# A change to a kernel

A Trainium2 kernel in raw Bass. Each change is traced through the code before it is run; then its result is given, and at the end why.

## The inputs

From the reference program:

~~~python
kernel_name = 'mk_perceiver_d1_seqx_r2_a6c956'
~~~

The reference program's inputs, by name, type and shape:

~~~text
x: float32 [8, 64, 512]
ctx_1024: float32 [8, 1601, 512]
L0_xattn_Wq: float32 [512, 512]
L0_xattn_bq: float32 [512]
L0_xattn_Wk: float32 [512, 512]
L0_xattn_bk: float32 [512]
L0_xattn_Wv: float32 [512, 512]
L0_xattn_bv: float32 [512]
L0_xattn_ln_gamma: float32 [512]
L0_xattn_ln_beta: float32 [512]
L0_attn_q_weight: float32 [512, 16, 32]
L0_attn_v_weight: float32 [512, 16, 32]
L0_attn_out_w: float32 [512, 512]
L0_attn_out_b: float32 [512]
L0_ffn_w_q: float32 [512, 512]
L0_ffn_w_k: float32 [512, 512]
L0_ffn_w_gate: float32 [512, 64]
L0_ffn_value_experts: float32 [8, 8, 512, 64]
L0_ffn_output_experts: float32 [8, 8, 64, 512]
~~~

## The kernel

This version passes the check below. Parts that the changes do not touch are left out, as marked.

~~~python
from contextlib import ExitStack
from math import sqrt
import concourse.bass as bass
from concourse import mybir
F32 = mybir.dt.float32
F32R = mybir.dt.float32r
BF16 = mybir.dt.bfloat16
ALU = mybir.AluOpType
ACT = mybir.ActivationFunctionType
AX_X = mybir.AxisListType.X
P = 128
MASKED = -1e30
LN_EPS = 1e-5
def perceiver_block(nc, a, out):
    B, S, D = a["x"].shape
    T = a["ctx_1024"].shape[1]
    N = B * S
    KC = D // P
    NT = N // P
    ROWS = 4
    CH = T // (P * ROWS)
    REM = T - CH * P * ROWS
    NSLOT = CH * ROWS + 1
    H1 = 16
    D1 = D // H1
    H2 = 8
    D2 = D // H2
    NE = 8
    NG = S // 16
    INV1 = 1.0 / sqrt(D1)
    SCALE2 = float(D2) ** -0.5
    NADD = NSLOT - 1
    SUMMED = [ROWS * c + ROWS - 1 for c in range(CH)] + [NADD]
    assert (N, D, KC, NT, CH, NG) == (512, 512, 4, 4, 3, 4) and 0 < REM < P
    with ExitStack() as ctx:
        def sb(name, shape, dt=F32):
            return ctx.enter_context(nc.sbuf_tensor(name, shape, dt))
        def sem(name):
            return ctx.enter_context(nc.semaphore(name))
        raw = sb("raw", [P, NSLOT, D])
        hi = sb("hi", [P, NSLOT, D], F32R)
        lo = sb("lo", [P, NSLOT, D], F32R)
        xres = sb("xres", [P, NT, D])
        xn = sb("xn", [P, NT, D])
        qT = sb("qT", [P, KC, N])
        g32 = sb("g32", [P, KC, D])
        mb = sb("mb", [P, KC, D])
        wk = sb("wk", [P, KC, D])
        kv = sb("kv", [P, B, D])
# ... lines 50 to 69 left out
        expo = sb("expo", [P, NT])
        stats = sb("stats", [P, NT, 6])
        mv = sb("mv", [P, NT, 2])
        vareps = sb("vareps", [P, NT])
        rstd = sb("rstd", [P, NT])
# ... lines 75 to 85 left out
        vv = sxf[:, 0:NG * H1 * (D1 + 1)].rearrange("p (g h e) -> p g h e", g=NG, h=H1)
# ... lines 87 to 95 left out
        bank = [ctx.enter_context(nc.psum_tensor(f"bank{n}", [P, 512], F32)) for n in range(8)]
        ld_x, ld_qv, ld_wq, ld_wv, ld_wk, ld_par = (sem(s) for s in ("ld_x", "ld_qv", "ld_wq", "ld_wv", "ld_wk", "ld_par"))
        ld_ctx = [sem(f"ld_ctx{c}") for c in range(CH + 1)]
        ld_wv2, ld_rows, ld_bvrow, ld_wg = (sem(s) for s in ("ld_wv2", "ld_rows", "ld_bvrow", "ld_wg"))
        ld_w = [sem("ld_w0"), sem("ld_w1")]
        consts, bfconst = sem("consts"), sem("bfconst")
        c_mm, c_done = sem("c_mm"), sem("c_done")
        s_stats, s_aggr, s_var, s_rstd, s_norm = (sem(s) for s in ("s_stats", "s_aggr", "s_var", "s_rstd", "s_norm"))
        xT_mm, xT_hi, xT_lo = sem("xT_mm"), sem("xT_hi"), sem("xT_lo")
        w_hi, w_lo = sem("w_hi"), sem("w_lo")
        q_mm, q_done = sem("q_mm"), sem("q_done")
        ctx_hi, ctx_lo, ctx_sum, sum_out = (sem(s) for s in ("ctx_hi", "ctx_lo", "ctx_sum", "sum_out"))
        gram_mm, g_act, g_dve, gt_mm, gh_done, gl_done = (sem(s) for s in ("gram_mm", "g_act", "g_dve", "gt_mm", "gh_done", "gl_done"))
        m_mm, m_done, kv_mm, kv_done = (sem(s) for s in ("m_mm", "m_done", "kv_mm", "kv_done"))
        s_mm, s_done, r_mm, rk_done, rv_done, r2_mm, r2_tmp, r2_done = (
            sem(s) for s in ("s_mm", "s_done", "r_mm", "rk_done", "rv_done", "r2_mm", "r2_tmp", "r2_done"))
        att_mm, y_done, xb_done, z_done, x1_done, ob_done = (
            sem(s) for s in ("att_mm", "y_done", "xb_done", "z_done", "x1_done", "ob_done"))
        qq_done, qq_hi, qq_lo, vv_mm, vv_done, vv_one = (sem(s) for s in ("qq_done", "qq_hi", "qq_lo", "vv_mm", "vv_done", "vv_one"))
        lg_mm, mx_done, nm_done, e_done, eT_mm, eT_done, pv_mm, rz_done, pv_done = (
            sem(s) for s in ("lg_mm", "mx_done", "nm_done", "e_done", "eT_mm", "eT_done", "pv_mm", "rz_done", "pv_done"))
        pT_mm, pT_hi, pT_lo, op_mm, x2_done = (sem(s) for s in ("pT_mm", "pT_hi", "pT_lo", "op_mm", "x2_done"))
# ... lines 118 to 125 left out
        def blocks(w):
            return w.rearrange("(k p) n -> p k n", p=P)
        def half(h):
            return slice(4 * h, 4 * h + 4)
        def chunk(c):
            return (slice(ROWS * c, ROWS * c + ROWS), P) if c < CH else (slice(CH * ROWS, CH * ROWS + 1), REM)
        def gram_cols(m):
            return min(m, KC - 2) * P
        def three(pe, dst, wh, wl, xh, xl, first, last):
            pe.matmul(dst, wh, xh, start=first, stop=False)
            pe.matmul(dst, wh, xl, start=False, stop=False)
            return pe.matmul(dst, wl, xh, start=False, stop=last)
        @block.sync
        def _(sp):
# ... lines 140 to 149 left out
            def load_ctx(b, c):
                r, k = chunk(c)
                if c < CH:
                    src = a["ctx_1024"][b, c * P * ROWS:(c + 1) * P * ROWS, :].rearrange("(p r) d -> p r d", r=ROWS)
                else:
                    src = a["ctx_1024"][b, CH * P * ROWS:T, :].rearrange("p (r d) -> p r d", r=1)
                sp.dma_start(raw[0:k, r, :], src).then_inc(ld_ctx[c], 16)
# ... lines 157 to 202 left out
            for i in range(NT):
                sp.wait_ge(fin, i + 1)
                sp.dma_start(outv[:, i, :], xres[:, i, :]).then_inc(st_out, 16)
            sp.wait_ge(st_out, 16 * NT)
        @block.gpsimd
        def _(pool):
# ... lines 209 to 213 left out
            pool.memset(ones[:, :], 1.0).then_inc(consts, 1)
            pool.memset(expo[:, :], -0.5).then_inc(consts, 1)
            pool.memset(neghalf[:, :].bitcast(F32), -0.5).then_inc(consts, 1)
            tie4 = tie[:, :].rearrange("p (g e) -> p g e", e=NE)
# ... lines 218 to 223 left out
            hm = headmask[:, :].rearrange("p (h d) -> p h d", d=D1)
            pool.affine_select(out=hm, in_=hm, compare_op=ALU.is_ge, fill=0.0, base=0,
                               pattern=[[-D1, 4], [0, D1]], channel_multiplier=1).then_inc(consts, 1)
            pool.wait_ge(consts, 11 + NE)
            pool.affine_select(out=hm, in_=hm, compare_op=ALU.is_ge, fill=0.0, base=D1 - 1,
                               pattern=[[D1, 4], [0, D1]], channel_multiplier=-1).then_inc(consts, 1)
            def rstd_of(n):
                pool.wait_ge(s_var, n)
                pool.tensor_tensor(rstd[:, :], vareps[:, :], expo[:, :], ALU.pow).then_inc(s_rstd, 1)
            rstd_of(1)
            pm = posmask[:, :].rearrange("p (s q) -> p s q", q=16)
            for t in range(P // 16):
                for k in ((-1, 1) if t else (1,)):
                    n = 2 * t - (1 if k < 0 else 0)
                    if n:
                        pool.wait_ge(bfconst, n)
# ... lines 240 to 244 left out
                               pattern=[[0, 4], [-1, S]], channel_multiplier=1).then_inc(bfconst, 1)
            pool.affine_select(out=cz[:, :, 0, :], in_=cz[:, :, 0, :], compare_op=ALU.is_ge, fill=MASKED, base=0,
                               pattern=[[0, 4], [-1, S]], channel_multiplier=1).then_inc(bfconst, 1)
            pool.wait_ge(bfconst, n0 + 2)
            pool.affine_select(out=cz[:, :, 0, :], in_=cz[:, :, 0, :], compare_op=ALU.is_ge, fill=MASKED, base=S - 1,
                               pattern=[[0, 4], [0, S]], channel_multiplier=-1).then_inc(bfconst, 1)
            pool.wait_ge(s_norm, NT)
            pool.wait_ge(ld_par, 80)
            for i in range(NT):
                pool.tensor_tensor(xres[:, i, :], xres[:, i, :], beta[:, :], ALU.add).then_inc(xb_done, 1)
            def sums(b, first):
                n = 0
                for t in range(1, NSLOT):
                    c, k = (t // ROWS, P) if t < CH * ROWS else (CH, REM)
                    if t % ROWS == 0 or t == 1:
                        pool.wait_ge(ld_ctx[c], b * 16 + 16)
                    if t > 1:
                        pool.wait_ge(ctx_sum, b * NADD + n)
                    elif not first:
                        pool.wait_ge(sum_out, b)
                    if t in SUMMED:
                        pool.wait_ge(ctx_lo, b * 4 + c + 1)
                    pool.tensor_tensor(psum_tmp[0:k, :], (raw[:, 0, :] if t == 1 else psum_tmp[0:k, :]), raw[0:k, t, :],
                                       ALU.add).then_inc(ctx_sum, 1)
                    n += 1
            sums(0, True)
            with pool.Fori(1, B) as b:
                sums(b, False)
            rstd_of(2)
            rstd_of(3)
            pool.wait_ge(x1_done, NT)
            pool.wait_ge(s_norm, 3 * NT)
            for i in range(NT):
                pool.tensor_tensor(xres[:, i, :], xres[:, i, :], out_b[:, :], ALU.add).then_inc(ob_done, 1)
            pool.wait_ge(r2_mm, B)
            pool.memset(vv[:, :, :, D1:D1 + 1], 1.0).then_inc(vv_one, 1)
            pool.wait_ge(r2_mm, B)
            pool.wait_ge(ld_rows, 48)
            pool.memset(wg_raw[:, :, H2 * NE:P], 0.0).then_inc(wg_hi_done, 1)
            rstd_of(4)
            pool.wait_ge(pv_mm, H1)
            pool.memset(vals[:, :, :, :], 0.0).then_inc(v_zero, 1)
            pool.wait_ge(v_zero, 1)
            pool.memset(vals[:, :, :, D2:D2 + 1], 1.0).then_inc(v_zero, 1)
            def add_values(e):
                for i in range(NT):
                    pool.wait_ge(v_gated, e * NT + i + 1)
                    v = vals[:, i, :, 0:D2]
                    pool.tensor_tensor(v, v, tmp[:, i % 2, :].rearrange("p (h k) -> p h k", k=D2), ALU.add).then_inc(v_added, 1)
            with pool.Fori(0, NE) as e:
                add_values(e)
        @block.scalar
        def _(act):
            def xT_high(n):
                for k in range(KC):
                    act.wait_ge(xT_mm, KC * n + k + 1)
                    act.activation(gh[:, k, :], bank[k][:, :], ACT.Copy).then_inc(xT_hi, 1)
            act.wait_ge(ld_wq, 16)
            act.activation(hi[:, half(1), :], raw[:, half(1), :], ACT.Copy).then_inc(w_hi, 1)
            act.wait_ge(ld_wv, 16)
            act.activation(wvh[:, :, :], raw[:, half(2), :], ACT.Copy).then_inc(w_hi, 1)
            xT_high(0)
            def ctx_high(b, c, first):
                r, k = chunk(c)
                act.wait_ge(ld_ctx[c], b * 16 + 16)
                if not first:
                    act.wait_ge(gram_mm, b * 4 + c - 3)
                act.activation(hi[0:k, r, :], raw[0:k, r, :], ACT.Copy).then_inc(ctx_hi, 1)
            def g_high(b, first):
                act.wait_ge(gram_mm, b * 4 + 4)
                if not first:
                    act.wait_ge(gl_done, b * 5)
                    act.wait_ge(gt_mm, b)
                act.activation(g32[:, 0, :], bank[0][:, :], ACT.Copy).then_inc(g_act, 1)
                act.activation(g32[:, 1, P:D], bank[1][:, P:D], ACT.Copy).then_inc(g_act, 1)
            def gh_high(b, first):
                if first:
                    act.wait_ge(q_mm, KC)
                else:
                    act.wait_ge(m_mm, b * 4)
                act.wait_ge(g_act, b * 2 + 2)
                act.wait_ge(g_dve, b + 1)
                act.activation(gh[:, 0, :], g32[:, 0, :], ACT.Copy).then_inc(gh_done, 1)
                act.activation(gh[:, 1, P:D], g32[:, 1, P:D], ACT.Copy).then_inc(gh_done, 1)
                act.activation(gh[:, 2:4, 2 * P:D], g32[:, 2:4, 2 * P:D], ACT.Copy).then_inc(gh_done, 1)
                act.wait_ge(gt_mm, b + 1)
                act.activation(gh[:, 1:4, 0:P], bank[3][:, 0:3 * P].rearrange("p (m n) -> p m n", n=P), ACT.Copy).then_inc(gh_done, 1)
                act.activation(gh[:, 2:4, P:2 * P], bank[4][:, 0:2 * P].rearrange("p (m n) -> p m n", n=P), ACT.Copy).then_inc(gh_done, 1)
            def m_copy(b):
                for m in range(KC):
                    act.wait_ge(m_mm, b * 4 + m + 1)
                    act.activation(mb[:, m, :], bank[5 + m % 2][:, :], ACT.Copy).then_inc(m_done, 1)
            ctx_high(0, 0, True)
            for c in range(1, 4):
# ... lines 339 to 350 left out
                gh_high(b, False)
            for c in range(1, 4):
                ctx_high(B - 1, c, False)
            g_high(B - 1, False)
            m_copy(B - 2)
            gh_high(B - 1, False)
            m_copy(B - 1)
            act.wait_ge(s_mm, 1)
            act.activation(scol[:, :, :], bank[0][:, 0:KC * B].rearrange("p (k b) -> p k b", b=B), ACT.Copy).then_inc(s_done, 1)
            act.wait_ge(r_mm, 1)
            act.activation(rk, bank[1][0:B, :], ACT.Copy).then_inc(rk_done, 1)
            def w_high(n, slot, count):
                act.wait_ge(ld_w[slot], 16 * count)
                act.activation(hi[:, half(slot), :], raw[:, half(slot), :], ACT.Copy).then_inc(w_hi, 1)
            w_high(W_Q1, 0, 1)
            w_high(W_OUT, 1, 1)
            xT_high(1)
            def regroup(t):
                return t.rearrange("p (g t q) -> p t g q", t=P // 16, q=16)
            for k in range(KC):
                act.wait_ge(q_mm, KC + k + 1)
                act.activation(regroup(qT[:, k, :]), bank[4 + k][:, :].rearrange("p (t g q) -> p t g q", g=NG, q=16),
                               ACT.Copy).then_inc(q_done, 1)
            for k in range(KC):
                act.wait_ge(q_done, KC + k + 1)
                act.activation(xn[:, k, :], qT[:, k, :], ACT.Square).then_inc(qq_done, 1)
            for k in range(KC):
                act.wait_ge(qq_done, k + 1)
                act.activation(wvh[:, k, :], xn[:, k, :], ACT.Copy).then_inc(qq_hi, 1)
            for g in range(NG):
                act.wait_ge(vv_mm, g + 1)
                act.activation(vv[:, g, :, 0:D1], bank[g][:, :].rearrange("p (h e) -> p h e", e=D1), ACT.Copy).then_inc(vv_done, 1)
            def exps(u, scale):
                act.wait_ge(nm_done, u + 1)
                if u >= 2:
                    act.wait_ge(eT_mm, u - 1)
                for s in range(4):
                    act.activation(ering[:, u % 2, s * P:(s + 1) * P], bank[u % 2][:, s * P:(s + 1) * P], ACT.Exp,
                                   bias=negmax[:, u % 2, s:s + 1], scale=scale).then_inc(e_done, 1)
# ... lines 390 to 392 left out
            for k in range(KC):
                act.wait_ge(pT_mm, k + 1)
                act.activation(wvh[:, k, :].rearrange("p (t g q) -> p g t q", g=NG, q=16),
                               bank[k][:, :].rearrange("p (g t q) -> p g t q", g=NG, q=16), ACT.Copy).then_inc(pT_hi, 1)
            act.wait_ge(op_mm, NT)
            w_high(W_K2, 1, 2)
            act.wait_ge(ld_wg, 16)
            act.wait_ge(wg_hi_done, 1)
            act.activation(wg_hi, wg_raw, ACT.Copy).then_inc(wg_hi_done, 1)
            xT_high(2)
            for k in range(KC):
                act.wait_ge(q_mm, 2 * KC + k + 1)
                act.activation(qT[:, k, :], bank[4 + k][:, :], ACT.Copy, scale=SCALE2).then_inc(q_done, 1)
            act.wait_ge(gl_mm, 1)
            act.activation(gateT[0:H2 * NE, :], bank[4][0:H2 * NE, :], ACT.Copy).then_inc(gT_done, 1)
            act.wait_ge(gl2_mm, 1)
            act.activation(gates, bank[5][:, 0:NT * H2 * NE], ACT.Exp, scale=-1.0).then_inc(ge_done, 1)
# ... lines 410 to 413 left out
            def expert_high(slot, count, used):
                act.wait_ge(ld_w[slot], count)
                act.wait_ge(used[0], used[1])
                act.activation(hi[:, half(slot), :], raw[:, half(slot), :], ACT.Copy).then_inc(w_hi, 1)
# ... lines 418 to 422 left out
            def oT_high(e, buf):
                for k in range(KC):
                    act.wait_ge(oT_mm, e * 4 + k + 1)
                    act.activation(buf[:, k, :], bank[4 + k][:, :], ACT.Copy).then_inc(oT_hi, 1)
            oT_high(0, wvh)
            oT_high(1, gh)
            with act.Fori(0, NE // 2 - 1) as j:
                e = j * 2 + 1
                for s, buf in ((0, wvh), (1, gh)):
                    act.wait_ge(out_mm, e + s)
                    act.wait_ge(ld_w[s], e * 8 + 120)
                    act.activation(hi[:, half(s), :], raw[:, half(s), :], ACT.Copy).then_inc(w_hi, 1)
                    oT_high(e + (s + 1), buf)
        @block.tensor
        def _(pe):
            pe.wait_ge(ld_qv, 32)
            for c in range(KC):
                for k in range(KC):
                    cols = slice(c * P, (c + 1) * P)
                    mm = pe.matmul(bank[7][:, cols], raw[:, k, cols], g32[:, k, cols], start=(k == 0), stop=(k == KC - 1))
            mm.then_inc(c_mm, 1)
            def transposes(n):
                for k in range(KC):
                    for i in range(NT):
                        pe.wait_ge(s_norm, NT * (0, 2, 3)[n] + i + 1)
                        mm = pe.transpose(bank[k][:, i * P:(i + 1) * P], xn[:, i, k * P:(k + 1) * P], ident[:, :])
                    mm.then_inc(xT_mm, 1)
            def project(slot, banks, done, width=P, slot_hi=None):
                for c in range(KC):
                    for k in range(KC):
                        cols = slice(c * P, (c + 1) * P)
                        mm = three(pe, bank[banks + c][:, :], hi[:, 4 * slot + k, cols], lo[:, 4 * slot + k, cols],
                                   gh[:, k, :], gl[:, k, :], k == 0, k == KC - 1)
                    mm.then_inc(done, 1)
            pe.wait_ge(consts, 12 + NE)
            transposes(0)
            pe.wait_ge(xT_lo, KC)
            pe.wait_ge(w_lo, 1)
            pe.wait_ge(c_done, 1)
            project(1, 4, q_mm)
            def gram(b, first):
                for c in range(CH + 1):
                    r, kk = chunk(c)
                    pe.wait_ge(ctx_lo, b * 4 + c + 1)
                    if c == 0 and not first:
                        pe.wait_ge(g_act, b * 2)
                        pe.wait_ge(g_dve, b)
                    for t in range(r.start, r.stop):
                        start, stop = t == 0, t == NSLOT - 1
                        for m in range(KC):
                            n0 = gram_cols(m)
                            dst = bank[m][:, n0:D] if m < 2 else bank[2][:, (m - 2) * 2 * P:(m - 1) * 2 * P]
                            rows = slice(m * P, (m + 1) * P)
                            wh, wl = hi[0:kk, t, rows], lo[0:kk, t, rows]
                            xh, xl = hi[0:kk, t, n0:D], lo[0:kk, t, n0:D]
                            pe.matmul(dst, wh, xh, start=start and m < 3, stop=False, skip_group_check=m > 1)
                            pe.matmul(dst, wh, xl, start=False, stop=False, skip_group_check=m > 1)
                            mm = pe.matmul(dst, wl, xh, start=False, stop=stop, skip_group_check=m > 1)
                    mm.then_inc(gram_mm, 1)
            def g_transposes(b, first):
                pe.wait_ge(g_act, b * 2 + 2)
                pe.wait_ge(g_dve, b + 1)
                if first:
                    pe.wait_ge(q_done, KC)
                else:
                    pe.wait_ge(gl_done, b * 5)
                for n in range(1, KC):
                    pe.transpose(bank[3][:, (n - 1) * P:n * P], g32[:, 0, n * P:(n + 1) * P], ident[:, :])
                for n in range(2, KC):
                    mm = pe.transpose(bank[4][:, (n - 2) * P:(n - 1) * P], g32[:, 1, n * P:(n + 1) * P], ident[:, :])
                mm.then_inc(gt_mm, 1)
            def kv_of(b, first):
                pe.wait_ge(gl_done, b * 5 + 5)
                if first:
                    pe.wait_ge(w_lo, 2)
                    pe.wait_ge(q_done, KC)
                    pe.wait_ge(ld_wk, 16)
                for m in range(KC):
                    if not (first and m < 2):
                        pe.wait_ge(m_done, b * 4 + m - 1)
                    for k in range(KC):
                        rows = slice(m * P, (m + 1) * P)
                        mm = three(pe, bank[5 + m % 2][:, :], gh[:, k, rows], gl[:, k, rows], wvh[:, k, :], wvl[:, k, :],
                                   k == 0, k == KC - 1)
                    mm.then_inc(m_mm, 1)
                pe.wait_ge(m_done, b * 4 + 4)
                if not first:
                    pe.wait_ge(kv_done, b)
                for c in range(KC):
                    for k in range(KC):
                        cols = slice(c * P, (c + 1) * P)
                        mm = pe.matmul(bank[7][:, cols], wk[:, k, cols], mb[:, k, cols], start=(k == 0), stop=(k == KC - 1))
                mm.then_inc(kv_mm, 1)
            gram(0, True)
            g_transposes(0, True)
            gram(1, False)
            kv_of(0, True)
            g_transposes(1, False)
            with pe.Fori(2, B) as b:
                gram(b, False)
                kv_of(b - 1, False)
                g_transposes(b, False)
            kv_of(B - 1, False)
            pe.wait_ge(sum_out, B)
            for b in range(B):
                for k in range(KC):
                    mm = pe.matmul(bank[0][:, k * B + b:k * B + b + 1], sx[:, b, k * P:(k + 1) * P], ones[:, :], start=True, stop=True)
            mm.then_inc(s_mm, 1)
            pe.wait_ge(s_done, 1)
            for n, w in ((1, wk), (2, g32)):
                if n == 2:
                    pe.wait_ge(ld_wv2, 16)
                for k in range(KC):
                    mm = pe.matmul(bank[n][0:B, :], scol[:, k, :], w[:, k, :], start=(k == 0), stop=(k == KC - 1))
                mm.then_inc(r_mm, 1)
            def rank2(b):
                if b == 0:
                    pe.wait_ge(ld_rows, 48)
                    pe.wait_ge(ld_bvrow, 16)
                if b >= 2:
                    pe.wait_ge(r2_tmp, b - 1)
                for c in range(KC):
                    cols = slice(c * P, (c + 1) * P)
                    mm = pe.matmul(bank[3 + b % 2][:, cols], a2[:, b, cols], b2[:, b, cols], start=True, stop=True)
                mm.then_inc(r2_mm, 1)
            def attend(i):
                if i == 2:
                    pe.wait_ge(kv_done, B)
                for b in (2 * i, 2 * i + 1):
                    pe.wait_ge(r2_done, b + 1)
                    for c in range(KC):
                        cols = slice(c * P, (c + 1) * P)
                        p0 = S * (b % 2)
                        mm = pe.matmul(bank[(5, 6, 7, 0)[i]][p0:p0 + S, cols], qT[:, c, b * S:(b + 1) * S], kv[:, b, cols],
                                       start=True, stop=True)
                mm.then_inc(att_mm, 1)
            for b in range(B):
                rank2(b)
                if b >= 3 and b % 2:
                    attend((b - 3) // 2)
            attend(NT - 1)
            transposes(1)
            pe.wait_ge(w_lo, 3)
            pe.wait_ge(xT_lo, 2 * KC)
            project(0, 4, q_mm)
            for g in range(NG):
                for c in range(KC):
                    pe.wait_ge(q_done, KC + c + 1)
                    mm = pe.matmul(bank[g][:, c * P:(c + 1) * P], qT[:, c, g * P:(g + 1) * P], cb[:, c, :], start=True, stop=True)
                mm.then_inc(vv_mm, 1)
            def logits_1(u):
                c, j = u // 4, slice(D1 * (u % 4), D1 * (u % 4) + D1)
                s = bank[u % 2]
                if u == 0:
                    pe.wait_ge(bfconst, 2 * (P // 16) + 2)
                    pe.wait_ge(vv_done, NG)
                if u < 2 or u % 4 == 0:
                    pe.wait_ge(qq_lo, c + 1)
# ... lines 581 to 589 left out
            def transpose_e(u):
                pe.wait_ge(e_done, 4 * (u + 1))
                if u >= 2:
                    pe.wait_ge(eT_done, u - 1)
                for s in range(4):
                    mm = pe.transpose(bank[2 + u % 2][:, s * P:(s + 1) * P], ering[:, u % 2, s * P:(s + 1) * P], ident[:, :])
                mm.then_inc(eT_mm, 1)
            def weigh(u, eT, values, d):
                pe.wait_ge(eT_done, min(u, H1 + 7) + 1)
                if u >= 2:
                    pe.wait_ge(pv_done, u - 1)
                for s in range(4):
                    mm = pe.matmul(bank[4 + u % 2][:, s * (d + 1):(s + 1) * (d + 1)], eT[:, s * P:(s + 1) * P], values(s),
                                   start=True, stop=True)
                mm.then_inc(pv_mm, 1)
# ... lines 605 to 686 left out
            def gated_T(e):
                pe.wait_ge(og_done, e * NT + NT)
                for k in range(KC):
                    if not isinstance(e, int) or e:
                        pe.wait_ge(oT_lo, e * 4 + k - 3)
                    for i in range(NT):
                        mm = pe.transpose(bank[4 + k][:, i * P:(i + 1) * P], xn[:, i, k * P:(k + 1) * P], ident[:, :])
                    mm.then_inc(oT_mm, 1)
            def output_products(e, slot, bh, bl, first, last):
                pe.wait_ge(oT_lo, e * 4 + 4)
                pe.wait_ge(w_lo, e + (7 + NE))
                for i in range(NT):
                    for k in range(KC):
                        rows = slice(i * P, (i + 1) * P)
                        mm = three(pe, bank[i][:, :], bh[:, k, rows], bl[:, k, rows], hi[:, 4 * slot + k, :],
                                   lo[:, 4 * slot + k, :], first and k == 0, last and k == KC - 1)
                    if last:
                        mm.then_inc(out_mm, 1)
                if not last:
                    mm.then_inc(out_mm, 1)
# ... lines 707 to 712 left out
                output_products(e, 1, gh, gl, False, False)
                gated_T(e + 2)
                output_products(e + 1, 0, wvh, wvl, False, False)
            output_products(NE - 1, 1, gh, gl, False, True)
        @block.vector
        def _(dve):
            def layer_norm(n):
                src = xn if n == 1 else xres
                for i in range(NT):
                    if n == 1:
                        dve.wait_ge(y_done, i + 1)
                    dve.bn_stats(stats[:, i, :], src[:, i, :]).then_inc(s_stats, 1)
                for i in range(NT):
                    dve.wait_ge(s_stats, NT * n + i + 1)
                    dve.bn_aggr(mv[:, i, :], stats[:, i, :]).then_inc(s_aggr, 1)
                dve.wait_ge(s_aggr, NT * n + NT)
                dve.tensor_scalar(vareps[:, :], mv[:, :, 1], LN_EPS, None, ALU.add).then_inc(s_var, 1)
                dve.wait_ge(s_rstd, n + 1)
                for i in range(NT):
                    dve.tensor_scalar(xn[:, i, :], src[:, i, :], mv[:, i, 0:1], rstd[:, i:i + 1],
                                      ALU.subtract, ALU.mult).then_inc(s_norm, 1)
            def xT_low(n):
                for k in range(KC):
                    dve.wait_ge(xT_hi, KC * n + k + 1)
                    dve.tensor_tensor(gl[:, k, :], bank[k][:, :], gh[:, k, :].bitcast(F32), ALU.subtract).then_inc(xT_lo, 1)
            dve.wait_ge(ld_x, 16)
            layer_norm(0)
            dve.wait_ge(w_hi, 1)
            dve.tensor_tensor(lo[:, half(1), :], raw[:, half(1), :], hi[:, half(1), :].bitcast(F32), ALU.subtract).then_inc(w_lo, 1)
            dve.wait_ge(c_mm, 1)
            dve.wait_ge(consts, 12 + NE)
            dve.scalar_tensor_tensor(out=cb[:, :, :], in0=bank[7][:, :].rearrange("p (k n) -> p k n", n=P), scalar=INV1,
                                     in1=headmask[:, :].unsqueeze(1).broadcast_to([P, KC, P]),
                                     op0=ALU.mult, op1=ALU.mult).then_inc(c_done, 1)
            xT_low(0)
            dve.wait_ge(w_hi, 2)
            dve.tensor_tensor(wvl[:, :, :], raw[:, half(2), :], wvh[:, :, :].bitcast(F32), ALU.subtract).then_inc(w_lo, 1)
            dve.wait_ge(ld_par, 80)
            for k in range(KC):
                dve.wait_ge(q_mm, k + 1)
                dve.tensor_scalar(qT[:, k, :], bank[4 + k][:, :], bq[:, k:k + 1], INV1, ALU.add, ALU.mult).then_inc(q_done, 1)
            def ctx_low(b, c):
                r, k = chunk(c)
                dve.wait_ge(ctx_hi, b * 4 + c + 1)
                dve.tensor_tensor(lo[0:k, r, :], raw[0:k, r, :], hi[0:k, r, :].bitcast(F32), ALU.subtract).then_inc(ctx_lo, 1)
            def g_copy(b, first):
                dve.wait_ge(gram_mm, b * 4 + 4)
                if not first:
                    dve.wait_ge(gh_done, b * 5)
                    dve.wait_ge(gt_mm, b)
                dve.tensor_copy(g32[:, 2:4, 2 * P:D], bank[2][:, :].rearrange("p (m n) -> p m n", m=2)).then_inc(g_dve, 1)
            def gl_low(b):
                def sub(o, i0, i1):
                    dve.tensor_tensor(o, i0, i1.bitcast(F32), ALU.subtract).then_inc(gl_done, 1)
                dve.wait_ge(gh_done, b * 5 + 3)
                dve.wait_ge(g_dve, b + 1)
                sub(gl[:, 0, :], g32[:, 0, :], gh[:, 0, :])
                sub(gl[:, 1, P:D], g32[:, 1, P:D], gh[:, 1, P:D])
                sub(gl[:, 2:4, 2 * P:D], g32[:, 2:4, 2 * P:D], gh[:, 2:4, 2 * P:D])
                dve.wait_ge(gh_done, b * 5 + 5)
                sub(gl[:, 1:4, 0:P], bank[3][:, 0:3 * P].rearrange("p (m n) -> p m n", n=P), gh[:, 1:4, 0:P])
                sub(gl[:, 2:4, P:2 * P], bank[4][:, 0:2 * P].rearrange("p (m n) -> p m n", n=P), gh[:, 2:4, P:2 * P])
            def kv_copy(b):
                dve.wait_ge(kv_mm, b + 1)
                dve.tensor_tensor(kv[:, b, :].rearrange("p (k n) -> p k n", n=P), bank[7][:, :].rearrange("p (k n) -> p k n", n=P),
                                  headmask[:, :].unsqueeze(1).broadcast_to([P, KC, P]), ALU.mult).then_inc(kv_done, 1)
            def sum_copy(b):
                dve.wait_ge(ctx_sum, b * NADD + NADD)
                dve.tensor_scalar(sx[:, b, :], psum_tmp[:, :], 1.0, None, ALU.mult).then_inc(sum_out, 1)
            for c in range(4):
                ctx_low(0, c)
# ... lines 784 to 795 left out
            for c in range(1, 4):
                ctx_low(B - 1, c)
            g_copy(B - 1, False)
            sum_copy(B - 1)
            kv_copy(B - 2)
            gl_low(B - 1)
            kv_copy(B - 1)
            dve.wait_ge(r_mm, 2)
            dve.scalar_tensor_tensor(out=rv, in0=bv8[:, :], scalar=float(T), in1=bank[2][0:B, :],
                                     op0=ALU.mult, op1=ALU.add).then_inc(rv_done, 1)
            for b in range(B):
                dve.wait_ge(r2_mm, b + 1)
                t = mb[:, b % 2, :]
                dve.tensor_tensor(t.rearrange("p (k n) -> p k n", n=P), bank[3 + b % 2][:, :].rearrange("p (k n) -> p k n", n=P),
                                  headmask[:, :].unsqueeze(1).broadcast_to([P, KC, P]), ALU.mult).then_inc(r2_tmp, 1)
                dve.wait_ge(r2_tmp, b + 1)
                dve.wait_ge(kv_done, b + 1)
                dve.tensor_tensor(kv[:, b, :], kv[:, b, :], t, ALU.add).then_inc(r2_done, 1)
            dve.wait_ge(s_norm, NT)
            for i in range(NT):
                dve.wait_ge(att_mm, i + 1)
                dve.tensor_tensor(xn[:, i, :], xn[:, i, :], bank[(5, 6, 7, 0)[i]][:, :], ALU.add).then_inc(y_done, 1)
            layer_norm(1)
            for i in range(NT):
                dve.wait_ge(s_norm, NT + i + 1)
                dve.tensor_tensor(mb[:, i, :], xn[:, i, :], gamma[:, :], ALU.mult).then_inc(z_done, 1)
            for i in range(NT):
                dve.wait_ge(z_done, i + 1)
                dve.wait_ge(xb_done, i + 1)
                dve.tensor_tensor(xres[:, i, :], xres[:, i, :], mb[:, i, :], ALU.add).then_inc(x1_done, 1)
            dve.wait_ge(x1_done, NT)
            layer_norm(2)
            def w_low(n, slot):
                dve.wait_ge(w_hi, n + 3)
                dve.tensor_tensor(lo[:, half(slot), :], raw[:, half(slot), :], hi[:, half(slot), :].bitcast(F32),
                                  ALU.subtract).then_inc(w_lo, 1)
            w_low(W_Q1, 0)
            w_low(W_OUT, 1)
            xT_low(1)
            for k in range(KC):
                dve.wait_ge(qq_hi, k + 1)
                dve.tensor_tensor(wvl[:, k, :], xn[:, k, :], wvh[:, k, :].bitcast(F32), ALU.subtract).then_inc(qq_lo, 1)
            def unit_max(u, scale):
                dve.wait_ge(lg_mm, u + 1)
                if u >= 2:
                    dve.wait_ge(e_done, 4 * (u - 1))
                blocks4 = bank[u % 2][:, :].rearrange("p (s n) -> p s n", n=P)
                dve.tensor_reduce(rz[:, u % 2, :], blocks4, AX_X, ALU.max).then_inc(mx_done, 1)
                dve.wait_ge(mx_done, u + 1)
                dve.tensor_scalar(negmax[:, u % 2, :], rz[:, u % 2, :], -scale, None, ALU.mult).then_inc(nm_done, 1)
            def unit_eT(u, dst):
                dve.wait_ge(eT_mm, u + 1)
                dve.tensor_copy(dst, bank[2 + u % 2][:, :]).then_inc(eT_done, 1)
            def unit_out(u, dst, d):
                dve.wait_ge(pv_mm, u + 1)
                o = bank[4 + u % 2][:, 0:4 * (d + 1)].rearrange("p (s e) -> p s e", e=d + 1)
                rzu = stats[:, :, u % 2]
                if u >= 2:
                    dve.wait_ge(pv_done, u - 1)
                dve.reciprocal(rzu, o[:, :, d]).then_inc(rz_done, 1)
                dve.wait_ge(rz_done, u + 1)
                dve.tensor_tensor(dst, o[:, :, 0:d], rzu.unsqueeze(2).broadcast_to([P, 4, d]), ALU.mult).then_inc(pv_done, 1)
            for u in range(H1 + 2):
                if u < H1:
# ... lines 860 to 868 left out
            for k in range(KC):
                dve.wait_ge(pT_hi, k + 1)
                dve.tensor_tensor(wvl[:, k, :].rearrange("p (t g q) -> p g t q", g=NG, q=16),
                                  bank[k][:, :].rearrange("p (g t q) -> p g t q", g=NG, q=16),
                                  wvh[:, k, :].bitcast(F32).rearrange("p (t g q) -> p g t q", g=NG, q=16),
                                  ALU.subtract).then_inc(pT_lo, 1)
            for i in range(NT):
                dve.wait_ge(op_mm, i + 1)
                dve.wait_ge(ob_done, i + 1)
                dve.tensor_tensor(xres[:, i, :], xres[:, i, :], bank[4 + i][:, :], ALU.add).then_inc(x2_done, 1)
            dve.wait_ge(x2_done, NT)
            layer_norm(3)
            w_low(W_K2, 1)
            dve.wait_ge(wg_hi_done, 2)
            dve.tensor_tensor(wg_lo, wg_raw, wg_hi.bitcast(F32), ALU.subtract).then_inc(wg_lo_done, 1)
            xT_low(2)
            for k in range(KC):
                dve.wait_ge(q_mm, 3 * KC + k + 1)
                dve.tensor_copy(mb[:, k, :], bank[k][:, :]).then_inc(k_done, 1)
            step = [0]
            def link(ins):
                step[0] += 1
                ins.then_inc(g_step, 1)
                dve.wait_ge(g_step, step[0])
            def by_head(t):
                return t.rearrange("p (g e) -> p g e", e=NE)
# ... lines 895 to 901 left out
            link(dve.tensor_tensor(by_head(gsel), by_head(gsel), gmax[:, :].unsqueeze(2).broadcast_to([P, NT * H2, NE]), ALU.is_equal))
            dve.tensor_tensor(gm, gsel, gates, ALU.mult).then_inc(gm_done, 1)
            w_low(W_VE, 0)
            for u in range(H1, H1 + 9):
# ... lines 906 to 912 left out
            def gated(e, first):
                g3 = gm.rearrange("p (i h e) -> p i h e", i=NT, h=H2)
                for i in range(NT):
                    dve.wait_ge(v_mm, e * NT + i + 1)
                    if not (first and i < 2):
                        dve.wait_ge(v_added, e * NT + i - 1)
                    g = g3[:, i, :, bass.ds(e, 1)] if not isinstance(e, int) else g3[:, i, :, e:e + 1]
                    dve.tensor_tensor(tmp[:, i % 2, :].rearrange("p (h k) -> p h k", k=D2),
                                      bank[4 + i][:, :].rearrange("p (h k) -> p h k", k=D2),
                                      g.broadcast_to([P, H2, D2]), ALU.mult).then_inc(v_gated, 1)
            def expert_lo(slot, count):
                dve.wait_ge(w_hi, count)
                dve.tensor_tensor(lo[:, half(slot), :], raw[:, half(slot), :], hi[:, half(slot), :].bitcast(F32),
                                  ALU.subtract).then_inc(w_lo, 1)
# ... lines 927 to 940 left out
            def oT_low(e, bufh, bufl):
                for k in range(KC):
                    dve.wait_ge(oT_hi, e * 4 + k + 1)
                    dve.tensor_tensor(bufl[:, k, :], bank[4 + k][:, :], bufh[:, k, :].bitcast(F32), ALU.subtract).then_inc(oT_lo, 1)
# ... lines 945 to 969 left out
def kernel(x, ctx_1024, L0_xattn_Wq, L0_xattn_bq, L0_xattn_Wk, L0_xattn_bk, L0_xattn_Wv, L0_xattn_bv,
# ... lines 971 to 975 left out
    D = x.shape[-1]
    E = L0_ffn_value_experts.shape[0]
# ... lines 978 to 990 left out
    for name, v in host.items():
        v = np.ascontiguousarray(v)
        arrays[f"in_{name}"] = v
        drams[name] = nc.dram_tensor(f"in_{name}", v.shape, mybir.dt.from_np(v.dtype), kind="ExternalInput").ap()
    out = nc.dram_tensor("out", x.shape, F32, kind="ExternalOutput").ap()
# ... lines 996 to 999 left out
~~~

## The check

Each version is built for the chip and then run in the instruction-level simulator with its race detector on. The run must end, and the outputs must be finite and agree with the reference within bounds. A version can fail by a data race, a semaphore race, a deadlock, NaN or inf, wrong values, a read of memory that it has not written, or a refusal by the build. The simulator fills memory that was never written with NaN and refuses most reads of bytes that still belong to an earlier tile. The race detector takes semaphore waits and drains, with what follows from them, as order. Queue order serves between TensorE's matmuls and transposes, except in the row-tile case below; on another engine it does not order a compute instruction's write after an earlier compute instruction's read, whatever the distance. It also counts as data races, when nothing orders them, two engines on one PSUM bank and 32-partition quadrant, reads included; two matmuls from different row tiles of one tiling mode into one bank and quadrant; and two Pool instructions in which different Q7 cores both read or both write the same 16 partitions, the cores being counted from each operand's start partition. A wait on an engine's compute instruction covers its earlier compute instructions. Most reads of SBUF or PSUM bytes last written under another tensor's name are refused, padding included.

## Change 1, to the kernel above

~~~diff
--- before.py
+++ after.py
@@ -100,7 +100,8 @@
         ld_w = [sem("ld_w0"), sem("ld_w1")]
         consts, bfconst = sem("consts"), sem("bfconst")
         c_mm, c_done = sem("c_mm"), sem("c_done")
-        s_stats, s_aggr, s_var, s_rstd, s_norm = (sem(s) for s in ("s_stats", "s_aggr", "s_var", "s_rstd", "s_norm"))
+        s_stats, s_aggr, s_var, s_rstd, s_norm = (
+            [sem(f"{s}{n}") for n in range(4)] for s in ("s_stats", "s_aggr", "s_var", "s_rstd", "s_norm"))
         xT_mm, xT_hi, xT_lo = sem("xT_mm"), sem("xT_hi"), sem("xT_lo")
         w_hi, w_lo = sem("w_hi"), sem("w_lo")
         q_mm, q_done = sem("q_mm"), sem("q_done")
@@ -227,10 +228,11 @@
             pool.wait_ge(consts, 11 + NE)
             pool.affine_select(out=hm, in_=hm, compare_op=ALU.is_ge, fill=0.0, base=D1 - 1,
                                pattern=[[D1, 4], [0, D1]], channel_multiplier=-1).then_inc(consts, 1)
-            def rstd_of(n):
-                pool.wait_ge(s_var, n)
-                pool.tensor_tensor(rstd[:, :], vareps[:, :], expo[:, :], ALU.pow).then_inc(s_rstd, 1)
-            rstd_of(1)
+            def rstd_of(n, i):
+                pool.wait_ge(s_var[n], i + 1)
+                pool.tensor_tensor(rstd[:, i:i + 1], vareps[:, i:i + 1], expo[:, 0:1], ALU.pow).then_inc(s_rstd[n], 1)
+            for i in range(NT):
+                rstd_of(0, i)
             pm = posmask[:, :].rearrange("p (s q) -> p s q", q=16)
             for t in range(P // 16):
                 for k in ((-1, 1) if t else (1,)):
@@ -248,7 +250,7 @@
             pool.wait_ge(bfconst, n0 + 2)
             pool.affine_select(out=cz[:, :, 0, :], in_=cz[:, :, 0, :], compare_op=ALU.is_ge, fill=MASKED, base=S - 1,
                                pattern=[[0, 4], [0, S]], channel_multiplier=-1).then_inc(bfconst, 1)
-            pool.wait_ge(s_norm, NT)
+            pool.wait_ge(s_norm[0], NT)
             pool.wait_ge(ld_par, 80)
             for i in range(NT):
                 pool.tensor_tensor(xres[:, i, :], xres[:, i, :], beta[:, :], ALU.add).then_inc(xb_done, 1)
@@ -270,18 +272,21 @@
             sums(0, True)
             with pool.Fori(1, B) as b:
                 sums(b, False)
-            rstd_of(2)
-            rstd_of(3)
-            pool.wait_ge(x1_done, NT)
-            pool.wait_ge(s_norm, 3 * NT)
+            for i in range(NT + 1):
+                if i < NT:
+                    rstd_of(1, i)
+                if i >= 1:
+                    rstd_of(2, i - 1)
             for i in range(NT):
+                pool.wait_ge(s_norm[2], i + 1)
                 pool.tensor_tensor(xres[:, i, :], xres[:, i, :], out_b[:, :], ALU.add).then_inc(ob_done, 1)
             pool.wait_ge(r2_mm, B)
             pool.memset(vv[:, :, :, D1:D1 + 1], 1.0).then_inc(vv_one, 1)
             pool.wait_ge(r2_mm, B)
             pool.wait_ge(ld_rows, 48)
             pool.memset(wg_raw[:, :, H2 * NE:P], 0.0).then_inc(wg_hi_done, 1)
-            rstd_of(4)
+            for i in range(NT):
+                rstd_of(3, i)
             pool.wait_ge(pv_mm, H1)
             pool.memset(vals[:, :, :, :], 0.0).then_inc(v_zero, 1)
             pool.wait_ge(v_zero, 1)
@@ -354,9 +359,9 @@
             g_high(B - 1, False)
             m_copy(B - 2)
             gh_high(B - 1, False)
-            m_copy(B - 1)
             act.wait_ge(s_mm, 1)
             act.activation(scol[:, :, :], bank[0][:, 0:KC * B].rearrange("p (k b) -> p k b", b=B), ACT.Copy).then_inc(s_done, 1)
+            m_copy(B - 1)
             act.wait_ge(r_mm, 1)
             act.activation(rk, bank[1][0:B, :], ACT.Copy).then_inc(rk_done, 1)
             def w_high(n, slot, count):
@@ -371,15 +376,10 @@
                 act.wait_ge(q_mm, KC + k + 1)
                 act.activation(regroup(qT[:, k, :]), bank[4 + k][:, :].rearrange("p (t g q) -> p t g q", g=NG, q=16),
                                ACT.Copy).then_inc(q_done, 1)
-            for k in range(KC):
-                act.wait_ge(q_done, KC + k + 1)
-                act.activation(xn[:, k, :], qT[:, k, :], ACT.Square).then_inc(qq_done, 1)
-            for k in range(KC):
+                act.activation(regroup(xn[:, k, :]), bank[4 + k][:, :].rearrange("p (t g q) -> p t g q", g=NG, q=16),
+                               ACT.Square).then_inc(qq_done, 1)
                 act.wait_ge(qq_done, k + 1)
                 act.activation(wvh[:, k, :], xn[:, k, :], ACT.Copy).then_inc(qq_hi, 1)
-            for g in range(NG):
-                act.wait_ge(vv_mm, g + 1)
-                act.activation(vv[:, g, :, 0:D1], bank[g][:, :].rearrange("p (h e) -> p h e", e=D1), ACT.Copy).then_inc(vv_done, 1)
             def exps(u, scale):
                 act.wait_ge(nm_done, u + 1)
                 if u >= 2:
@@ -442,12 +442,13 @@
                     mm = pe.matmul(bank[7][:, cols], raw[:, k, cols], g32[:, k, cols], start=(k == 0), stop=(k == KC - 1))
             mm.then_inc(c_mm, 1)
             def transposes(n):
-                for k in range(KC):
-                    for i in range(NT):
-                        pe.wait_ge(s_norm, NT * (0, 2, 3)[n] + i + 1)
+                for i in range(NT):
+                    pe.wait_ge(s_norm[(0, 2, 3)[n]], i + 1)
+                    for k in range(KC):
                         mm = pe.transpose(bank[k][:, i * P:(i + 1) * P], xn[:, i, k * P:(k + 1) * P], ident[:, :])
-                    mm.then_inc(xT_mm, 1)
-            def project(slot, banks, done, width=P, slot_hi=None):
+                        if i == NT - 1:
+                            mm.then_inc(xT_mm, 1)
+            def project(slot, banks, done):
                 for c in range(KC):
                     for k in range(KC):
                         cols = slice(c * P, (c + 1) * P)
@@ -491,7 +492,7 @@
                 for n in range(2, KC):
                     mm = pe.transpose(bank[4][:, (n - 2) * P:(n - 1) * P], g32[:, 1, n * P:(n + 1) * P], ident[:, :])
                 mm.then_inc(gt_mm, 1)
-            def kv_of(b, first):
+            def kv_of(b, first, between):
                 pe.wait_ge(gl_done, b * 5 + 5)
                 if first:
                     pe.wait_ge(w_lo, 2)
@@ -505,6 +506,7 @@
                         mm = three(pe, bank[5 + m % 2][:, :], gh[:, k, rows], gl[:, k, rows], wvh[:, k, :], wvl[:, k, :],
                                    k == 0, k == KC - 1)
                     mm.then_inc(m_mm, 1)
+                between()
                 pe.wait_ge(m_done, b * 4 + 4)
                 if not first:
                     pe.wait_ge(kv_done, b)
@@ -516,25 +518,27 @@
             gram(0, True)
             g_transposes(0, True)
             gram(1, False)
-            kv_of(0, True)
-            g_transposes(1, False)
+            kv_of(0, True, lambda: g_transposes(1, False))
             with pe.Fori(2, B) as b:
                 gram(b, False)
-                kv_of(b - 1, False)
-                g_transposes(b, False)
-            kv_of(B - 1, False)
+                kv_of(b - 1, False, lambda: g_transposes(b, False))
             pe.wait_ge(sum_out, B)
+            pe.wait_ge(g_act, 2 * B)
             for b in range(B):
                 for k in range(KC):
                     mm = pe.matmul(bank[0][:, k * B + b:k * B + b + 1], sx[:, b, k * P:(k + 1) * P], ones[:, :], start=True, stop=True)
             mm.then_inc(s_mm, 1)
             pe.wait_ge(s_done, 1)
-            for n, w in ((1, wk), (2, g32)):
-                if n == 2:
-                    pe.wait_ge(ld_wv2, 16)
+            def sum_rows(n, w):
                 for k in range(KC):
                     mm = pe.matmul(bank[n][0:B, :], scol[:, k, :], w[:, k, :], start=(k == 0), stop=(k == KC - 1))
                 mm.then_inc(r_mm, 1)
+            def v_rows():
+                pe.wait_ge(g_dve, B)
+                pe.wait_ge(ld_wv2, 16)
+                sum_rows(2, g32)
+            sum_rows(1, wk)
+            kv_of(B - 1, False, v_rows)
             def rank2(b):
                 if b == 0:
                     pe.wait_ge(ld_rows, 48)
@@ -548,12 +552,12 @@
             def attend(i):
                 if i == 2:
                     pe.wait_ge(kv_done, B)
+                pe.wait_ge(r2_done, 2 * i + 2)
                 for b in (2 * i, 2 * i + 1):
-                    pe.wait_ge(r2_done, b + 1)
                     for c in range(KC):
                         cols = slice(c * P, (c + 1) * P)
                         p0 = S * (b % 2)
-                        mm = pe.matmul(bank[(5, 6, 7, 0)[i]][p0:p0 + S, cols], qT[:, c, b * S:(b + 1) * S], kv[:, b, cols],
+                        mm = pe.matmul(bank[(5, 6, 7, 4)[i]][p0:p0 + S, cols], qT[:, c, b * S:(b + 1) * S], kv[:, b, cols],
                                        start=True, stop=True)
                 mm.then_inc(att_mm, 1)
             for b in range(B):
@@ -716,27 +720,27 @@
             output_products(NE - 1, 1, gh, gl, False, True)
         @block.vector
         def _(dve):
-            def layer_norm(n):
+            def norm_front(n, i):
                 src = xn if n == 1 else xres
-                for i in range(NT):
-                    if n == 1:
-                        dve.wait_ge(y_done, i + 1)
-                    dve.bn_stats(stats[:, i, :], src[:, i, :]).then_inc(s_stats, 1)
-                for i in range(NT):
-                    dve.wait_ge(s_stats, NT * n + i + 1)
-                    dve.bn_aggr(mv[:, i, :], stats[:, i, :]).then_inc(s_aggr, 1)
-                dve.wait_ge(s_aggr, NT * n + NT)
-                dve.tensor_scalar(vareps[:, :], mv[:, :, 1], LN_EPS, None, ALU.add).then_inc(s_var, 1)
-                dve.wait_ge(s_rstd, n + 1)
-                for i in range(NT):
-                    dve.tensor_scalar(xn[:, i, :], src[:, i, :], mv[:, i, 0:1], rstd[:, i:i + 1],
-                                      ALU.subtract, ALU.mult).then_inc(s_norm, 1)
+                dve.bn_stats(stats[:, i, :], src[:, i, :]).then_inc(s_stats[n], 1)
+                dve.wait_ge(s_stats[n], i + 1)
+                dve.bn_aggr(mv[:, i, :], stats[:, i, :]).then_inc(s_aggr[n], 1)
+                dve.wait_ge(s_aggr[n], i + 1)
+                dve.tensor_scalar(vareps[:, i:i + 1], mv[:, i, 1:2], LN_EPS, None, ALU.add).then_inc(s_var[n], 1)
+            def norm_back(n, i):
+                src = xn if n == 1 else xres
+                dve.wait_ge(s_rstd[n], i + 1)
+                dve.tensor_scalar(xn[:, i, :], src[:, i, :], mv[:, i, 0:1], rstd[:, i:i + 1],
+                                  ALU.subtract, ALU.mult).then_inc(s_norm[n], 1)
             def xT_low(n):
                 for k in range(KC):
                     dve.wait_ge(xT_hi, KC * n + k + 1)
                     dve.tensor_tensor(gl[:, k, :], bank[k][:, :], gh[:, k, :].bitcast(F32), ALU.subtract).then_inc(xT_lo, 1)
             dve.wait_ge(ld_x, 16)
-            layer_norm(0)
+            for i in range(NT):
+                norm_front(0, i)
+            for i in range(NT):
+                norm_back(0, i)
             dve.wait_ge(w_hi, 1)
             dve.tensor_tensor(lo[:, half(1), :], raw[:, half(1), :], hi[:, half(1), :].bitcast(F32), ALU.subtract).then_inc(w_lo, 1)
             dve.wait_ge(c_mm, 1)
@@ -799,11 +803,15 @@
             sum_copy(B - 1)
             kv_copy(B - 2)
             gl_low(B - 1)
-            kv_copy(B - 1)
             dve.wait_ge(r_mm, 2)
             dve.scalar_tensor_tensor(out=rv, in0=bv8[:, :], scalar=float(T), in1=bank[2][0:B, :],
                                      op0=ALU.mult, op1=ALU.add).then_inc(rv_done, 1)
-            for b in range(B):
+            kv_copy(B - 1)
+            def w_low(n, slot):
+                dve.wait_ge(w_hi, n + 3)
+                dve.tensor_tensor(lo[:, half(slot), :], raw[:, half(slot), :], hi[:, half(slot), :].bitcast(F32),
+                                  ALU.subtract).then_inc(w_lo, 1)
+            def rank2_add(b):
                 dve.wait_ge(r2_mm, b + 1)
                 t = mb[:, b % 2, :]
                 dve.tensor_tensor(t.rearrange("p (k n) -> p k n", n=P), bank[3 + b % 2][:, :].rearrange("p (k n) -> p k n", n=P),
@@ -811,30 +819,39 @@
                 dve.wait_ge(r2_tmp, b + 1)
                 dve.wait_ge(kv_done, b + 1)
                 dve.tensor_tensor(kv[:, b, :], kv[:, b, :], t, ALU.add).then_inc(r2_done, 1)
-            dve.wait_ge(s_norm, NT)
-            for i in range(NT):
+            def part1_out(i):
+                dve.wait_ge(s_norm[0], i + 1)
                 dve.wait_ge(att_mm, i + 1)
-                dve.tensor_tensor(xn[:, i, :], xn[:, i, :], bank[(5, 6, 7, 0)[i]][:, :], ALU.add).then_inc(y_done, 1)
-            layer_norm(1)
-            for i in range(NT):
-                dve.wait_ge(s_norm, NT + i + 1)
+                dve.tensor_tensor(xn[:, i, :], xn[:, i, :], bank[(5, 6, 7, 4)[i]][:, :], ALU.add).then_inc(y_done, 1)
+                dve.wait_ge(y_done, i + 1)
+                norm_front(1, i)
+            def part1_residual(i):
+                norm_back(1, i)
+                dve.wait_ge(s_norm[1], i + 1)
                 dve.tensor_tensor(mb[:, i, :], xn[:, i, :], gamma[:, :], ALU.mult).then_inc(z_done, 1)
-            for i in range(NT):
                 dve.wait_ge(z_done, i + 1)
                 dve.wait_ge(xb_done, i + 1)
                 dve.tensor_tensor(xres[:, i, :], xres[:, i, :], mb[:, i, :], ALU.add).then_inc(x1_done, 1)
-            dve.wait_ge(x1_done, NT)
-            layer_norm(2)
-            def w_low(n, slot):
-                dve.wait_ge(w_hi, n + 3)
-                dve.tensor_tensor(lo[:, half(slot), :], raw[:, half(slot), :], hi[:, half(slot), :].bitcast(F32),
-                                  ALU.subtract).then_inc(w_lo, 1)
+                dve.wait_ge(x1_done, i + 1)
+                norm_front(2, i)
             w_low(W_Q1, 0)
+            for b in range(B):
+                rank2_add(b)
+            for i in range(NT + 2):
+                if i < NT:
+                    part1_out(i)
+                if 1 <= i <= NT:
+                    part1_residual(i - 1)
+                if i >= 2:
+                    norm_back(2, i - 2)
             w_low(W_OUT, 1)
             xT_low(1)
             for k in range(KC):
                 dve.wait_ge(qq_hi, k + 1)
                 dve.tensor_tensor(wvl[:, k, :], xn[:, k, :], wvh[:, k, :].bitcast(F32), ALU.subtract).then_inc(qq_lo, 1)
+            for g in range(NG):
+                dve.wait_ge(vv_mm, g + 1)
+                dve.tensor_copy(vv[:, g, :, 0:D1], bank[g][:, :].rearrange("p (h e) -> p h e", e=D1)).then_inc(vv_done, 1)
             def unit_max(u, scale):
                 dve.wait_ge(lg_mm, u + 1)
                 if u >= 2:
@@ -876,8 +893,11 @@
                 dve.wait_ge(op_mm, i + 1)
                 dve.wait_ge(ob_done, i + 1)
                 dve.tensor_tensor(xres[:, i, :], xres[:, i, :], bank[4 + i][:, :], ALU.add).then_inc(x2_done, 1)
-            dve.wait_ge(x2_done, NT)
-            layer_norm(3)
+                dve.wait_ge(x2_done, i + 1)
+                norm_front(3, i)
+                if i >= 1:
+                    norm_back(3, i - 1)
+            norm_back(3, NT - 1)
             w_low(W_K2, 1)
             dve.wait_ge(wg_hi_done, 2)
             dve.tensor_tensor(wg_lo, wg_raw, wg_hi.bitcast(F32), ALU.subtract).then_inc(wg_lo_done, 1)
~~~

### Trace

1. The diff, hunk by hunk.
- `s_stats … s_norm` become lists of four semaphores each, 15 more in all.
- `rstd_of(n, i)` works on one column of `rstd`/`vareps`/`expo`. Pool interleaves norms 1 and 2, and waits `s_norm[2]` per row block before `out_b`.
- ACT: `scol` goes before `m_copy(B-1)`. Square now reads `bank[4+k]`, and the `vv` copy leaves ACT.
- PE: `transposes` puts i outermost. `project` loses two parameters. `kv_of` gains `between`, holding `g_transposes` or `v_rows`. The sum products move ahead of `kv_of(B-1)`. `attend(3)` uses bank 4.
- DVE: norms split into front/back, `rv` goes before `kv_copy(B-1)`, `w_low(W_Q1, 0)` precedes the rank-2 loop, and `vv` is copied here. Norm 3 is interleaved with x2.

2. Norm 0. `expo[:, 0:1]` is read after `pool.wait_ge(consts, 11 + NE)`, as the four-column read was. DVE issues four fronts, then four backs; Pool answers columns 0..3 in order. `mv[:, i, 1:2]` and `vareps[:, i:i+1]` are both [P,1], and all Pool operands start at partition 0. The counts are 1..4 per list entry.

3. Can Pool and DVE deadlock over norms 1 and 2? Pool's order is (1,0), (1,1), (2,0), (1,2), (2,1), (1,3), (2,2), (2,3). DVE trip 0 makes front(1,0). Trip 1 makes front(1,1), back(1,0), front(2,0). Trip 2 makes front(1,2), back(1,1), front(2,1), then back(2,0), which needs `s_rstd[2]` = 1; Pool needs `s_var[1]` ≥ 2 and `s_var[2]` ≥ 1, both posted. Trip 3: back(1,2) needs Pool's fourth item, after (2,0). Trips 4 and 5 finish (1,3), (2,2), (2,3). Every request precedes its answer.

4. Are the reused statistics safe on DVE, where queue order does not order a write after a read? `stats[:, i]`: front waits `s_aggr[n]`. `mv[:, i]`: the read in back(1,i) is covered by `dve.wait_ge(s_norm[1], i + 1)`, and back(0,i) by `s_norm[0]`. `vareps[:, i]`: Pool's read is covered by `s_rstd`. `rstd[:, i]`: Pool's write for norm 2 waits `s_var[2]`, posted after back(1,i). For norm 3, `wait_ge(x2_done, i + 1)` covers all earlier DVE work, including the `rzu` reads in `stats`. All four buffers are ordered.

5. Shared tiles. `xn[:, i]` is rewritten by back(2,i) after the gamma product, closed by `z_done`. `mb[:, i]` receives that product after the rank-2 adds; the intervening `y_done` wait covers those. Pool's `out_b` addition into `xres[:, i]` waits `s_norm[2]` ≥ i+1, hence follows back(2,i), front(2,i) and the x1 addition on DVE. The removed `x1_done` wait is covered by that.

6. `transposes(1)` now starts at `s_norm[2]` = 1, while `part1_out(3)` has yet to read its bank. That read is bank 4, and the transposes write banks 0–3; the old bank 0 would have met them. Does `attend(3)` collide in bank 4 with `rank2(7)`? It waits `r2_done` ≥ 8, and DVE's read of bank 4 for b = 7 precedes that. `project(0, 4, q_mm)` waits `xT_lo` ≥ 8, behind every norm.

7. `xT_mm` fires at i = 3 for k = 0, 1, 2, 3, so it still counts k+1. ACT reads bank k while PE writes a higher bank. For `transposes(2)`, s_norm[3] follows the `pT_lo` reads of banks 0–3 on DVE and, through `pT_hi`, those on ACT; DVE's x2 reads are in banks 4–7.

8. `kv_of(0, True, g_transposes(1))`: PE posts m_mm 1..4, then needs g_act 4, g_dve 2, gl_done 5. ACT does `g_high(1)` before `m_copy(0)`, and DVE does `g_copy(1)` before `kv_copy(0)`, by the pattern of the printed tail. So both arrive without kv_mm. `gh_high(1)` may then rewrite gh, having m_mm ≥ 4; the remaining kv products read only wk and mb. Last trip b = 7: `kv_of(6)` holds `g_transposes(7)`, with gt_mm 8. Banks 3 and 4 are freed by gl_done 35.

9. Tail. PE waits sum_out 8 and g_act 16, which free banks 0 and 1 from `g_high(7)`. ACT does `m_copy(6)`, `gh_high(7)`, then `scol`, so s_done is reachable. `sum_rows(1, wk)` gives r_mm 1. `kv_of(7)` needs gl_done 40, and DVE reaches `gl_low(7)` after kv_mm 7. After m_mm 32, `v_rows` waits g_dve 8, which frees bank 2, then ld_wv2. Its product gives r_mm 2; DVE runs `rv` and `kv_copy(7)` after it. kv_mm 8 waits on ACT's m_done 32, which does not need r_mm.

10. Suspicion: `rk` and `rv` are now written, and the rows perhaps loaded, before kv_mm 8 has read `wk` and `mb`. Where those views lie, and what SP waits on before the Wv reload, is in lines left out. g32's printed readers end at gl_done 40, which does not need kv_mm 8. Nothing printed places rk, rv, a2 or b2 in wk or mb; Pool's r2_mm wait before `vv` hints at sx. Nothing printed turns this into a fault.

11. Attend. At b = 3, `attend(0)` waits r2_done 2, from r2_mm 2, already issued; at the end it needs 8, after `rank2(7)`. `w_low(W_Q1, 0)` stands before these adds and needs `w_high(W_Q1)`, which follows `rk` on ACT; no printed line makes ACT's part wait on rank 2. lo slots 0–3 were last read by the Gram products, before kv_mm 8.

12. ACT's Square reads the same `bank[4+k]` values as the qT copy and regroups them alike, so the values agree. PE's reads of xn are over at q_mm. Later writes to banks 4 and 5 in `weigh` follow e_done, posted after all of these ACT reads.

13. `vv` on DVE: fp32 PSUM to SBUF, in columns 0:D1, while Pool writes column D1. `logits_1(0)` still waits vv_done 4 before reusing banks 0 and 1. DVE waits vv_mm after the qq_lo loop, and PE's vv products need only q_done, so there is no cycle.

14. `project`'s dropped parameters are unused in the printed body; its later calls are left out. The 256 semaphores that the Trainium skill gives a NeuronCore, of which some are reserved, leave room for 15 more beside those printed.

15. Weighing: the printed lines close every new overlap. The riskiest access is `attend(3)` into bank 4, closed by `pe.wait_ge(r2_done, 2 * i + 2)`. What remains is step 10's unseen aliases and SP waits. The forecast is that the version passes.

Verdict before the run: it passes the check (chance of passing: 77 in 100).

### Result

The version passed the check.

## Why change 1 passed

A near version failed with a data race:

~~~text
PsumBankConflict: PSUM bank conflict (core 0): DVE READ(bank4) and the earlier PE WRITE(bank4) both use PSUM bank 4, partitions 0-31, and nothing orders them: the earlier instruction is PE instruction #1978 and engine DVE is only synchronized with PE instructions through #1968.
Prior Instruction I-1912 :  PE Matmult out=[dt.float32@bank4_set+128:[[512, 64], [1, 128]]] in=[dt.float32@kv_set+3200:[[4096, 128], [1, 128]], dt.float32@qT_set+896:[[2048, 128], [1, 64]]] start_tensor_calc=True stop_tensor_calc=True tile_size=(128, 64) tile_position=(0, 0) 
[cut]
~~~

From that version to this one:

~~~diff
--- before.py
+++ after.py
@@ -553,6 +553,6 @@
                 if i == 2:
                     pe.wait_ge(kv_done, B)
+                pe.wait_ge(r2_done, 2 * i + 2)
                 for b in (2 * i, 2 * i + 1):
-                    pe.wait_ge(r2_done, b + 1)
                     for c in range(KC):
                         cols = slice(c * P, (c + 1) * P)
~~~

The tightest spot is `attend(3)`. The change moves its output from bank 0 to bank 4, and `rank2(7)` also writes bank 4 (3 + 7 % 2). DVE reads that bank in `rank2_add(7)`, over all partitions.

The guard is `pe.wait_ge(r2_done, 2 * i + 2)`: at i = 3 PE needs `r2_done` 8 before its first write. DVE posts the eighth only after waiting on `r2_tmp` 8, the increment of its bank-4 read.

The near version waited `r2_done` b + 1 inside the loop. For b = 6 that is 7, so PE could write bank 4, partitions 0–63, while DVE still read it for b = 7. The message fits: `kv_set+3200` is 6·512 + 128 and `qT_set+896` is 512 + 6·64, so the matmul named is b = 6, c = 1, in bank 4 at column 128. The DVE read is not named, but the lines leave only `rank2_add(7)`: the wait for `r2_done` 7 covers the read for b = 5, and `part1_out(3)` waits `att_mm` 4. The numbers agree: #1978 is ten past #1968, as this matmul is ten past the last one of `rank2(7)`, with the eight of `attend(2)` and b = 6, c = 0 between.

The rule is that two engines on one PSUM bank and 32-partition quadrant need an order. The PSUM page states it as a hardware error, and the message applies it.

In the original kernel the same per-b wait was harmless, because `attend(3)` wrote bank 0 and rank 2 used banks 3 and 4.

The trace in hindsight. The forecast was right. Step 6 decided it: "It waits r2_done ≥ 8, and DVE's read of bank 4 for b = 7 precedes that", which recounts as 2·3 + 2 = 8. It names the hazard on which the near version failed. One phrase of step 6 is too wide: `xT_lo` ≥ 8 is behind norms 0 to 2, not "every norm", since norm 3 comes later; nothing rests on it.

Step 8's ACT and DVE order in the loop rests on left-out lines, "by the pattern of the printed tail". Step 10 leaves open where `rk`, `rv`, `a2` and `b2` lie and what SP waits on. Step 14 sums no semaphores, some declarations being left out. The pass settles these three for the simulator run and its build; a run on a chip is not shown (not run).

To carry over. When a matmul's output is moved to another PSUM bank, find that bank's last reader on another engine, and check that the wait before the first write, not only before a later one, covers that read.
